# A change to a kernel

A Trainium2 kernel in raw Bass. Each change is traced through the code before it is run; then its result is given, and at the end why.

## The inputs

From the reference program:

~~~python
kernel_name = 'mk_decoder_preln_d1_seqx_r8_b0f0e4'
~~~

The reference program's inputs, by name, type and shape:

~~~text
x: float32 [64, 64, 128]
ctx_1024: float32 [64, 64, 128]
L0_attn_Wv: float32 [128, 128]
L0_attn_bv: float32 [128]
L0_attn_Wo: float32 [128, 128]
L0_attn_bo: float32 [128]
L0_ffn_router_w: float32 [7, 128]
L0_ffn_routing_bias: float32 [7]
L0_ffn_sw1: float32 [352, 128]
L0_ffn_sw2: float32 [128, 352]
L0_ffn_sw3: float32 [352, 128]
L0_ffn_ew1: float32 [7, 352, 128]
L0_ffn_ew2: float32 [7, 128, 352]
L0_ffn_ew3: float32 [7, 352, 128]
~~~

## The kernel

This version passes the check below. Parts that the changes do not touch are left out, as marked.

~~~python
from contextlib import ExitStack
import concourse.bass as bass
from concourse import mybir
P = 128
D = 128
S = 64
B = 64
H = 16
DK = D // H
NB = P // S
U = B // NB
G = 2
HG = H // G
HP = H // 2
E = 7
NE = E + 1
I = 352
NTOK = B * S
CH = 3
LAST = I - (CH - 1) * P
SLOTS = (NTOK + E * (P - 1)) // P
NROW = 4
HALF = D + 2
ROW = 2 * HALF
WT, TOK = D, D + 1
LATE = 25
EARLY = 4
SPLIT = 8
PATCHED = 4
RING = 8
CHUNK = 4
VW = 2 * 2 * DK
K_DIRECT = RING // CHUNK
NOWHERE = 1.0e6
EPS = 1e-5
KNEE = 8.0
Q_KNEE = 1.0 + 2.718281828459045 ** -KNEE
F32 = mybir.dt.float32
I32 = mybir.dt.int32
ALU = mybir.AluOpType
ACT = mybir.ActivationFunctionType
AX = mybir.AxisListType
def build(nc, x, ctxk, ctxv, wv, bv, wo, bo, rw, rb, wup, wdn, ident, hmask, tri, small, tokens, out):
    ctx = ExitStack()
    with ctx:
        def sb(name, shape, dt=F32):
            return ctx.enter_context(nc.sbuf_tensor(name, shape, dt))
        sems = {}
        def sem(name):
            if name not in sems:
                sems[name] = ctx.enter_context(nc.semaphore(name))
            return sems[name]
# ... lines 53 to 59 left out
        x_all = rows_all[:, :, HALF:HALF + D]
# ... lines 61 to 65 left out
        wup_sb = sb("wup_sb", [P, NE, 2 * I])
        wdn_sb = sb("wdn_sb", [P, NE, CH, D])
# ... lines 68 to 80 left out
        tri_sb = sb("tri_sb", [P, 2, P])
# ... lines 82 to 86 left out
        nowhere_row = sb("nowhere_row", [P, ROW])
# ... lines 88 to 95 left out
        NORM = {"s": 0, "p": 1, "x": 2}
# ... lines 97 to 110 left out
        psum = ctx.enter_context(nc.psum_tensor("psum", [P, 8, 512], F32))
        bank = [psum[:, i, :] for i in range(8)]
# ... lines 113 to 136 left out
        e1 = {n: sb(f"e1_{n}", [P, E]) for n in ("n", "tiles", "ctiles")}
        se_cmp = sb("se_cmp", [P, SLOTS, E])
        se_f = sb("se_f", [P, SLOTS])
        slot_expert = sb("slot_expert", [P, SLOTS], I32)
        ps_pre, ps_tot = bank[4][:, 0:E * U], bank[4][:, E * U:2 * E * U]
        load = lambda eng, dst, src, name: eng.dma_start(dst, src).then_inc(sem(name), 16)
        sums_of = lambda v, h2: v[S * h2:S * (h2 + 1), :].rearrange("p (a s e) -> p a s e", s=2, e=2 * DK)[
            :, :, 1, DK * h2:DK * (h2 + 1)]
        def at(unit):
            return unit + 1
        def steps(eng, body, n, head, tail, turn=2):
            for t in range(head):
                body(t, t % turn)
            with eng.Fori(0, (n - head - tail) // turn) as i:
                for k in range(turn):
                    body(i * turn + (head + k), (head + k) % turn)
            for t in range(n - tail, n):
                body(t, t % turn)
        LAG = {"norm": 0, "xT": 0, "proj": 1, "S_s": 1, "soft_s": 2, "out": 3, "xb": 3, "q": 4, "pv_x": 5, "on_x": 6, "st_x": 7}
        LAST_LAG = max(LAG.values())
        px_turn = lambda t: t + 1
        HT_BATCHES = [range(4 * n, 4 * n + 4) for n in range(7)] + [range(28, 30), range(30, 31), range(31, 32)]
        FIRST_HT = 33
        LAST_FULL = U + LAG["soft_s"]
        def phase_a(body, first=0, last=U + LAST_LAG):
            for t in range(first, last):
                u = {k: t - d for k, d in LAG.items()}
                body(t, u, lambda k: 0 <= u[k] < U)
        def wait_apart(eng, *waits):
            waits = [(name, value if isinstance(value, int) else eng.snap(eng.to_reg(value))) for name, value in waits]
            eng.wait_ge(sem("ready"), 1)
            for name, value in waits:
                eng.wait_ge(sem(name), value)
        def expert_of(s, engine):
            return nc.values_load_multi_w_load_instructions(
                slot_expert[0:1, s:s + 1] if isinstance(s, int) else slot_expert[0:1, bass.ds(s, 1)],
                engines=[engine], min_val=0, max_val=E - 1,
                skip_runtime_bounds_check_because="a count of 0/1 comparisons, clamped to E - 1 by DVE")[1][0]
        def early_unit(u):
            return isinstance(u, int) and u < 2
        def first_unit(u):
            return isinstance(u, int) and u < 1
        block = ctx.enter_context(nc.Block())
        o_dram = nc.dram_tensor("attention_out", (U, NB, H, S, DK), F32, kind="Internal").ap()
        o_rows = o_dram.rearrange("u b h q d -> (u b h q d)").rearrange("(u p c) -> u p c", p=P, c=D)
        hs_dram = nc.dram_tensor("sorted_rows", (SLOTS * P, ROW), F32, kind="Internal").ap()
        hs_halves = hs_dram.rearrange("r (k c) -> (r k) c", k=2)
        hs_tiles = hs_dram.rearrange("(s p) c -> p s c", p=P)
        kpack = nc.dram_tensor("cross_keys", (S, U, NB, D), F32, kind="Internal").ap()
        xv = x.rearrange("(u p) d -> p u d", p=P)
        @block.sync
        def _(sp):
# ... lines 189 to 198 left out
            def cross_keys(c, heads):
                units = slice(CHUNK * c, CHUNK * (c + 1))
                place = slice(CHUNK * (c % 2), CHUNK * (c % 2 + 1))
                for g in range(G):
                    for h in heads:
                        rows = slice(S * g + DK * h, S * g + DK * (h + 1))
                        if c >= K_DIRECT:
                            load(sp, kx[rows, place, :, h, :].rearrange("p u b k -> p (u b) k"),
                                 kpack[DK * h:DK * (h + 1), units, :, S * g:S * (g + 1)].rearrange("p u b k -> p (u b) k"),
                                 f"l_kx{c % 2}")
                            continue
                        for b in range(NB):
                            load(sp, kx[rows, place, b, h, :], ctxk[S * b + DK * h:S * b + DK * (h + 1), units, S * g:S * (g + 1)],
                                 f"l_kx{c % 2}")
            def cross_values(u):
                if u >= RING:
                    sp.wait_ge(sem("x_pv"), G * (u - RING + 1))
                for h2 in range(2):
                    rows = slice(S * h2, S * (h2 + 1))
                    load(sp, vx[rows, u % RING, :].rearrange("p (a e) -> p a e", e=VW)[:, :, DK * h2:DK * (h2 + 1)],
                         ctxv[rows, u, :].rearrange("p (a d) -> p a d", d=DK), f"l_vx{u % RING}")
            def keys(c, q, half):
                if c < 2 and q == 0 and half == 0:
                    sp.wait_ge(sem(f"kx_zero{c}"), 1)
                if c >= 2 and q == 0 and half == 0:
                    sp.wait_ge(sem("x_sc"), CHUNK * (c - 1))
                    sp.wait_ge(sem(f"k_packed{c // 2}"), 16 * NB)
                cross_keys(c, (2 * q + half,))
            def body(t, u, live):
                if live("out"):
                    sp.wait_ge(sem("s_on"), at(u["out"]))
                    for b in range(NB):
                        load(sp, o_dram[u["out"], b, :, :, :].rearrange("h q d -> q h d"),
                             on["s"][S * b:S * (b + 1), :, :, :].rearrange("p a c d -> p (a c) d"), "s_out")
                if 0 <= t - 2 < U:
                    if t == 2:
                        sp.wait_ge(sem("vx_ready"), 2)
                    cross_values(t - 2)
                if live("out"):
                    sp.wait_ge(sem("s_out"), 16 * NB * at(u["out"]))
                    if u["out"] >= 2:
                        sp.wait_ge(sem("s_oT"), at(u["out"]) - 2)
                    load(sp, orow[u["out"] % 2][:], o_rows[u["out"], :, :], f"w_rows{u['out'] % 2}")
                if t < U:
                    keys(t // CHUNK, t % CHUNK, 0)
                    keys(t // CHUNK, t % CHUNK, 1)
                for tile in prefill_of_step(t):
                    load(sp, hs_tiles[:, tile, :], nowhere_row[:, :], "prefilled")
                if t == U - 6:
                    load(sp, rb_sb[:], rb.partition_broadcast(P), "l_router")
                if t == U - 5:
                    load(sp, small_sb[:], small.partition_broadcast(P), "l_router")
                if t == U - 3:
                    load(sp, tok_sb[:], tokens, "l_router")
                if t == U - 2:
                    load(sp, tri_sb[:], tri, "l_router")
            def prefill_of_step(t):
                first, last = [min(max(s - 3, 0), U - 3) + min(max(s - 14, 0), SLOTS - U + 3) for s in (t, t + 1)]
                return range(first, last)
            sp.wait_ge(sem("nowhere"), 3)
            phase_a(body)
            sp.wait_ge(sem("b_sent"), 16 * LATE)
            sp.wait_ge(sem("h_sent"), 16 * (U - LATE))
            for s in range(SPLIT):
                if s >= 2:
                    sp.wait_ge(sem(f"c_row{s % 2}"), 16 * (s // 2))
                load(sp, hs_all[:, s, 0:HALF], hs_tiles[:, s, 0:HALF], f"c_row{s % 2}")
            sp.wait_ge(sem("x_sent"), 16 * (U - LATE))
# ... lines 267 to 275 left out
        N_FIRST, N_SECOND, N_ROUTER = 16 * 4, 16 * 3, 16 * 4
        V_UNIT = 16 * 2
        N_WEIGHT = 9
        def keys_landed(c):
            return sum(16 * H * (1 if d >= K_DIRECT else NB) for d in range(c % 2, c + 1, 2))
        @block.gpsimd
        def _(pool):
            nc.gpsimd.memset(mhalf[:], -0.5).then_inc(sem("ready"), 1)
            nc.gpsimd.memset(zero[:], 0.0).then_inc(sem("zeroed"), 1)
            for i in range(2):
                nc.gpsimd.memset(mv[i][:], 1.0).then_inc(sem("mv_set"), 1)
            nc.gpsimd.memset(nowhere_row[:, 0:TOK], 0.0).then_inc(sem("nowhere"), 1)
            nc.gpsimd.memset(nowhere_row[:, HALF:ROW], 0.0).then_inc(sem("nowhere"), 1)
            nc.gpsimd.memset(nowhere_row[:, TOK:HALF], NOWHERE).then_inc(sem("nowhere"), 1)
            nc.gpsimd.memset(et["pad"][:], 0.0).then_inc(sem("pad_zero"), 1)
            nc.gpsimd.memset(rows_all[:, :, HALF + D:ROW], 0.0).then_inc(sem("row_ends"), 1)
            pool.wait_ge(sem("row_ends"), 1)
            for i in range(2):
# ... lines 294 to 300 left out
            def normed(k, t, u, dst, free):
                i = t % 2
                if free is not None and u >= 1:
                    pool.wait_ge(sem(free), u)
                nc.gpsimd.tensor_scalar(dst, x_all[:, u, :], nmean[i][:, NORM[k]:NORM[k] + 1], rs[i][:, NORM[k]:NORM[k] + 1],
                                        ALU.add, ALU.mult).then_inc(sem(f"{k}_xn"), 1)
            def body(t, u, live):
# ... lines 308 to 326 left out
                if live("xb"):
                    if u["xb"] == 0:
                        pool.wait_ge(sem("obias"), 1)
                    pool.wait_ge(sem("p_xn"), at(u["xb"]))
                    nc.gpsimd.tensor_tensor(x_all[:, u["xb"], :], x_all[:, u["xb"], :], obias[:], ALU.add).then_inc(sem("p_xb"), 1)
                if live("q"):
                    pool.wait_ge(sem("s_mv"), at(u["q"]))
# ... lines 334 to 343 left out
                if live("proj"):
# ... lines 345 to 347 left out
                    nc.gpsimd.tensor_tensor(
                        k_s[:], pT[:].rearrange("p (b k) -> p b k", b=NB).unsqueeze(2).broadcast_to([P, NB, HG, S]),
                        hmask_sb[:, 0:HG].unsqueeze(1).unsqueeze(3).broadcast_to([P, NB, HG, S]), ALU.mult).then_inc(sem("s_khd"), 1)
                if live("norm") or live("st_x"):
                    pool.wait_ge(sem("px_rs"), px_turn(t))
# ... lines 353 to 364 left out
                if live("st_x"):
                    normed("x", t, u["st_x"], h_all[:, u["st_x"], :], None)
                if t == 2:
                    nc.gpsimd.memset(wdn_sb[0:P - LAST, :, CH - 1, :], 0.0).then_inc(sem("overlap_zero"), 1)
                    pool.wait_ge(sem("overlap_zero"), 1)
            phase_a(body)
            pool.wait_ge(sem("prefilled"), 16 * SLOTS)
            for n in range(EARLY):
                g = gT[n % 2][:].rearrange("p c q -> p (c q)")
                pool.wait_ge(sem("f_act"), at(n))
                pool.wait_ge(sem("up_out"), at(n))
                nc.gpsimd.tensor_tensor(g, g, early_up[n % 2], ALU.mult).then_inc(sem("early_g"), 1)
            pool.wait_ge(sem("x_xn"), U)
            pool.wait_ge(sem("weight_steps"), N_WEIGHT)
            pool.wait_ge(sem("placed"), 3)
            def scatter(table, where, n, rows, name):
                pool.indirect_dma_start(
                    out=table, out_offset=bass.IndirectOffsetOnAxis(ap=where[:, n:n + 1], axis=0),
                    in_=rows, in_offset=None).then_inc(sem(name), 16)
            def pause(k):
                if k >= 1:
                    pool.wait_ge(sem("paused"), k)
                nc.gpsimd.memset(rest, 0.0).then_inc(sem("paused"), 1)
# ... lines 388 to 397 left out
            def put_rows(p):
                pool.indirect_dma_start(
                    out=out, out_offset=bass.IndirectOffsetOnAxis(ap=token[p][:, 0:1], axis=0),
                    in_=yrow[p][:, :], in_offset=None,
                    bounds_check=NTOK - 1, oob_is_err=False).then_inc(sem(f"c_put{p}"), 16)
            def put(s, p):
                wait_apart(pool, ("f_y", at(s + U)))
                put_rows(p)
            for s in range(PATCHED):
                pool.wait_ge(sem("f_y"), at(s + U))
                pool.wait_ge(sem(f"c_x{s}"), 16)
                nc.gpsimd.tensor_tensor(yrow[s][:], yrow[s][:], hs_all[:, s, HALF:HALF + D], ALU.add).then_inc(sem("patched"), 1)
                pool.wait_ge(sem("patched"), s + 1)
                put_rows(s)
# ... lines 412 to 419 left out
        def _(pe):
            def keep_clock(n, into):
                for _ in range(n):
                    nc.tensor.matmul(into[:, 0:2 * P], nowhere_row[:, 0:P], nowhere_row[:, 0:2 * P], start=True, stop=True)
# ... lines 424 to 427 left out
            def scores(k, u, q, keys):
                if u >= 1:
                    pe.wait_ge(sem(f"{k}_prT"), G * u)
                for g, b in ((0, 0), (1, 1), (0, 1), (1, 0)):
                    last = nc.tensor.matmul(ps_s[k][g][S * b:S * (b + 1), :], q[S * g:S * (g + 1), S * b:S * (b + 1)],
                                            keys[S * g:S * (g + 1), b, :, :].rearrange("p h k -> p (h k)"),
                                            start=True, stop=True)
                last.then_inc(sem(f"{k}_sc"), 1)
            def turn(k, u, g):
                pe.wait_ge(sem(f"{k}_exp"), G * u + g + 1)
                for i in range(4):
                    last = nc.tensor.transpose(ps_s[k][g][:, i * P:(i + 1) * P],
                                               pr[k][:, g, 2 * i:2 * i + 2, :].rearrange("p h k -> p (h k)"), id_sb[:])
                last.then_inc(sem(f"{k}_turn"), 1)
            def weigh(k, u, g, values):
                pe.wait_ge(sem(f"{k}_prT"), G * u + g + 1)
                if g == 0 and u >= 1:
                    pe.wait_ge(sem(f"{k}_on"), u)
                for b in range(NB):
                    for i in range(4):
                        pair = NB * (4 * g + i) + b
                        last = nc.tensor.matmul(ps_wT[k][VW * i:VW * (i + 1), g, S * b:S * (b + 1)],
                                                values[:, VW * pair:VW * (pair + 1)],
                                                prT[k][:, g, i, S * b:S * (b + 1)], start=True, stop=True,
                                                tile_position=(0, VW * i))
                last.then_inc(sem(f"{k}_pv"), 1)
            def turn_back(k, u):
                pe.wait_ge(sem(f"{k}_oe"), at(u))
                for g in range(G):
                    last = nc.tensor.transpose(ps_w[k][:, P * g:P * (g + 1)], oT[k][:, g, :], id_sb[:])
                last.then_inc(sem(f"{k}_ot"), 1)
            def turn_rows(n):
                if n >= 2:
                    pe.wait_ge(sem("r_hTall"), n - 1)
                pe.wait_ge(sem("x_xn"), HT_BATCHES[n][-1] + 1)
                for k, unit in enumerate(HT_BATCHES[n]):
                    last = nc.tensor.transpose(bank[n % 2][:, P * k:P * (k + 1)], h_all[:, unit, :], id_sb[:])
                last.then_inc(sem("r_hT"), 1)
            def route(n):
                pe.wait_ge(sem("r_hTall"), n + 1)
                for unit in HT_BATCHES[n]:
                    nc.tensor.matmul(ps_r[:, unit, :], hT_all[:, unit, :], rw_sb[:], start=True, stop=True).then_inc(sem("r_r"), 1)
            def query(u):
                pe.wait_ge(sem("s_xn"), at(u))
                nc.tensor.transpose(ps_qT, xn["s"][:], id_sb[:]).then_inc(sem("s_qT"), 1)
            def cross_scores(u):
                if u % CHUNK == 0:
                    pe.wait_ge(sem(f"l_kx{u // CHUNK % 2}"), keys_landed(u // CHUNK))
                pe.wait_ge(sem("x_q"), at(u))
                scores("x", u, qT, kx[:, u % RING, :, :, :])
            def cross_weighed(u):
                pe.wait_ge(sem(f"l_vx{u % RING}"), V_UNIT * (u // RING + 1))
                weigh("x", u, 0, vx[:, u % RING, :])
                weigh("x", u, 1, vx[:, u % RING, :])
            def turn_output(u):
                pe.wait_ge(sem(f"w_rows{u % 2}"), 16 * (u // 2 + 1))
                if u == 0:
                    pe.wait_ge(sem("obias"), 1)
                if u >= 1:
                    pe.wait_ge(sem("x_q"), u)
                nc.tensor.transpose(ps_oT, orow[u % 2][:], id_sb[:]).then_inc(sem("s_oT"), 1)
            def project(u):
                pe.wait_ge(sem("s_onT"), at(u))
                nc.tensor.matmul(ps_wo, onT[:], wo_sb[:], start=True, stop=True).then_inc(sem("s_wo"), 1)
            def body(t, u, live):
                if live("q"):
                    query(u["q"])
                if live("proj"):
                    pe.wait_ge(sem("p_xnT"), at(u["proj"]))
                    for b in range(NB):
                        for j in range(4):
                            h2, k = j // 2, S * b + VW * (j % 2)
                            last = nc.tensor.matmul(
                                ps_v[VW * j:VW * (j + 1), S * b:S * (b + 1)], xnT[:, k:k + VW],
                                wv_sb[:].rearrange("p (a c d) -> p c a d", a=HP, c=2)[:, h2, :, :], start=True, stop=True,
                                tile_position=(0, VW * j))
                    last.then_inc(sem("p_pv"), 1)
                    for j in range(4):
                        rows = slice(VW * j, VW * (j + 1))
                        last = nc.tensor.matmul(ps_pT[rows, :], wv_sb[:, rows], xnT[:], start=True, stop=True, tile_position=(0, VW * j))
                    last.then_inc(sem("p_p"), 1)
                if t in (2, 3):
                    keep_clock(4, bank[3])
                if live("on_x"):
                    turn_back("x", u["on_x"])
                if live("q"):
                    cross_scores(u["q"])
                if live("soft_s"):
                    turn("s", u["soft_s"], 0)
# ... lines 517 to 550 left out
                    pe.wait_ge(sem("l_second"), N_SECOND)
                    pe.wait_ge(sem("bvrows"), 1)
                    nc.tensor.matmul(ps_bias, bvrows_sb[:], wo_sb[:], start=True, stop=True).then_inc(sem("bias"), 1)
            phase_a(body, last=LAST_FULL)
            query(U - 2)
            turn_back("x", U - 4)
            cross_scores(U - 2)
            cross_weighed(U - 3)
            route(0)
            turn_rows(2)
            turn_output(U - 1)
            project(U - 1)
            turn("x", U - 2, 0)
            turn("x", U - 2, 1)
            turn_rows(3)
            query(U - 1)
            turn_back("x", U - 3)
            cross_scores(U - 1)
            cross_weighed(U - 2)
            route(1)
            turn_rows(4)
            route(2)
            turn("x", U - 1, 0)
            turn("x", U - 1, 1)
            turn_back("x", U - 2)
            route(3)
            cross_weighed(U - 1)
            turn_rows(5)
            turn_back("x", U - 1)
            route(4)
            turn_rows(6)
            route(5)
            turn_rows(7)
            route(6)
            turn_rows(8)
            route(7)
            turn_rows(9)
            route(8)
            route(9)
            pe.wait_ge(sem("l_w"), 16 * (2 * NE + 4 * CH))
            pe.wait_ge(sem("overlap_zero"), 1)
            pe.wait_ge(sem("r_hTall"), len(HT_BATCHES))
            def up(n, p, weights, tokens):
                for ps, first, done in ((ps_gate, 0, "f_gate"), (ps_up, I, "f_up")):
                    for c in range(CH):
                        start = first + min(c * P, I - P)
                        last = nc.tensor.matmul(ps[p][:, c * P:(c + 1) * P], weights[:, start:start + P], tokens,
                                                start=True, stop=True)
                    last.then_inc(sem(done), 1)
            def down(n, p, expert):
                if isinstance(n, int) and n < EARLY:
                    pe.wait_ge(sem("early_g"), at(n))
                else:
                    pe.wait_ge(sem("f_g"), at(n) - EARLY)
                if isinstance(n, int) and 2 <= n < EARLY + 2:
                    pe.wait_ge(sem("y_out"), at(n) - 2)
                elif not early_unit(n):
                    pe.wait_ge(sem("f_y"), at(n) - 2)
                for c in range(CH):
                    last = nc.tensor.matmul(ps_y[p], gT[p][:, c, :], wdn_sb[:, expert, c, :], start=(c == 0), stop=(c == CH - 1))
                last.then_inc(sem("f_down"), 1)
            def shared_up(n, p):
                up(n, p, wup_sb[:, E, :], hT_all[:, n, :])
            def shared(n, p):
                down(n, p, E)
                shared_up(n + 2, p)
            def early_bank(n):
                pe.wait_ge(sem("f_act"), at(n) - 2)
                pe.wait_ge(sem("up_out"), at(n) - 2)
# ... lines 620 to 622 left out
            shared_up(2, 0)
            pe.wait_ge(sem("l_router"), N_ROUTER)
            pe.wait_ge(sem("chosen"), 1)
            by_et = rt["oh"][:].rearrange("p u e -> p e u")
            nc.tensor.matmul(ps_pre, tri_sb[:, 0, :], by_et, start=True, stop=True)
            nc.tensor.matmul(ps_tot, tri_sb[:, 1, :], by_et, start=True, stop=True).then_inc(sem("counted"), 1)
            for n in range(EARLY):
                down(n, n % 2, E)
# ... lines 631 to 640 left out
            def to_hT(s, p):
                pe.wait_ge(sem("c_fx"), at(s))
                if not early_unit(s):
                    pe.wait_ge(sem("f_hT"), at(s) - 2)
                nc.tensor.transpose(ps_fhT[p], fx[p][:], id_sb[:]).then_inc(sem("c_hT"), 1)
            def routed_up(s, p):
                pe.wait_ge(sem("c_w"), at(s))
                pe.wait_ge(sem("f_hT"), at(s))
                up(s + U, p, wtile[p][:], fhT[p][:])
            def routed(s, p):
                tail = isinstance(s, int)
                down(s + U, p, expert_of(s, mybir.EngineType.PE))
                if not (tail and s + 3 >= SLOTS):
                    to_hT(s + 3, 1 - p)
                if not (tail and s + 2 >= SLOTS):
                    routed_up(s + 2, p)
            pe.wait_ge(sem("experts"), 1)
            to_hT(0, 0)
            to_hT(1, 1)
            down(U - 2, 0, E)
            routed_up(0, 0)
            down(U - 1, 1, E)
            to_hT(2, 0)
            routed_up(1, 1)
            steps(pe, routed, SLOTS, 2, 4)
        @block.scalar
        def _(act):
            act.wait_ge(sem("zeroed"), 1)
            vx_all, kx_second = ring[:, RING * NB * HG * S:], kx[:, CHUNK:RING, :, :, :].rearrange("p u b h k -> p (u b h k)")
            nc.scalar.copy(vx_all, zero[:, 0:1].broadcast_to([P, RING * 4 * P])).then_inc(sem("vx_zero"), 1)
            act.wait_ge(sem("ready"), 1)
            nc.scalar.activation(warm[:], mhalf[:, 0:1], ACT.Exp)
            act.wait_ge(sem("v_ones"), 4)
            def exp(k, t, u, g):
                act.wait_ge(sem(f"{k}_sub"), G * u + g + 1)
                if k == "x":
                    act.wait_ge(sem("s_rs"), at(u))
                nc.scalar.activation(pr[k][:, g, :, :], pr[k][:, g, :, :], ACT.Exp,
                                     scale=rs[t % 2][:, 0:1] if k == "x" else float(DK) ** -0.5).then_inc(sem(f"{k}_exp"), 1)
            def turned(k, u, g):
                act.wait_ge(sem(f"{k}_turn"), G * u + g + 1)
                if u >= 1:
                    act.wait_ge(sem(f"{k}_pv"), G * (u - 1) + g + 1)
                nc.scalar.copy(prT[k][:, g, :, :].rearrange("p i q -> p (i q)"), ps_s[k][g]).then_inc(sem(f"{k}_prT"), 1)
            def evicted(k, u):
                act.wait_ge(sem(f"{k}_pv"), G * at(u))
                if u >= 1:
                    act.wait_ge(sem(f"{k}_ot"), u)
                nc.scalar.copy(oT[k][:], ps_wT[k]).then_inc(sem(f"{k}_oe"), 1)
            def bulk_of_step(t):
                if t in (2, 6, 10, 14, 18, 22):
                    load(act, x_all[:, t + 6:t + 10, :], xv[:, t + 6:t + 10, :], f"l_x{t + 6}")
                if t in (3, 4, 7, 8, 11, 12):
                    c, b = t // 4 + 1 - (t % 4 == 0), (t + 1) % 4
                    units = slice(RING * c, RING * (c + 1))
                    load(act, kpack[:, units, b, :], ctxk[S * b:S * (b + 1), units, :], f"k_packed{c}")
                if 9 <= t < 9 + 2 * NE:
                    e, half = (t - 9) // 2, slice(I * ((t - 9) % 2), I * ((t - 9) % 2 + 1))
                    load(act, wup_sb[:, e, half], wup[:, e, half], "l_w")
                if 19 <= t < 19 + 4 * CH:
                    c, experts = (t - 19) // 4, slice(2 * ((t - 19) % 4), 2 * ((t - 19) % 4 + 1))
                    rows = slice(0 if c < CH - 1 else P - LAST, P)
                    load(act, wdn_sb[rows, experts, c, :], wdn[experts, c * P:min((c + 1) * P, I), :].rearrange("e i c -> i e c"), "l_w")
            def turned_rows(n):
                act.wait_ge(sem("r_hT"), n + 1)
                units = HT_BATCHES[n]
                nc.scalar.copy(hT_all[:, units[0]:units[-1] + 1, :].rearrange("p u d -> p (u d)"),
                               bank[n % 2][:, 0:P * len(units)]).then_inc(sem("r_hTall"), 1)
            def query(u):
                act.wait_ge(sem("s_qT"), at(u))
                if u >= 1:
                    act.wait_ge(sem("x_sc"), u)
                nc.scalar.copy(qT[:], ps_qT).then_inc(sem("x_q"), 1)
            def output(u):
                act.wait_ge(sem("s_oT"), at(u))
                if u >= 1:
                    act.wait_ge(sem("s_wo"), u)
                nc.scalar.copy(onT[:], ps_oT).then_inc(sem("s_onT"), 1)
            def body(t, u, live):
                if live("pv_x"):
                    turned("x", u["pv_x"], 0)
                    turned("x", u["pv_x"], 1)
                if live("q"):
                    query(u["q"])
                if live("proj"):
                    act.wait_ge(sem("p_p"), at(u["proj"]))
                    act.wait_ge(sem("p_pv"), at(u["proj"]))
                    if u["proj"] >= 1:
                        act.wait_ge(sem("s_khd"), u["proj"])
                        act.wait_ge(sem("s_sc"), u["proj"])
                    nc.scalar.activation(pT[:], ps_pT, ACT.Identity, bias=bv_sb[:, 0:1]).then_inc(sem("p_pT"), 1)
                if live("soft_s"):
                    exp("s", t, u["soft_s"], 0)
                    exp("s", t, u["soft_s"], 1)
                if live("proj"):
                    if u["proj"] >= 2:
                        act.wait_ge(sem("s_pv"), G * (u["proj"] - 1))
                    for h2 in range(2):
                        rows = slice(S * h2, S * (h2 + 1))
                        last = nc.scalar.copy(v_s[u["proj"] % 2][rows, :].rearrange("p (a b e) -> p b a e", a=HP, b=NB)[:, :, :, DK * h2:DK * (h2 + 1)],
                                              ps_v[rows, :].rearrange("p (b a d) -> p b a d", a=HP, b=NB))
                    last.then_inc(sem("p_v"), 1)
                if live("soft_s"):
                    turned("s", u["soft_s"], 0)
                    turned("s", u["soft_s"], 1)
                bulk_of_step(t)
                if live("pv_x"):
                    evicted("x", u["pv_x"])
                if live("soft_s"):
                    evicted("s", u["soft_s"])
                if live("out"):
                    output(u["out"])
                if live("q"):
                    exp("x", t, u["q"], 0)
                if live("xT"):
                    act.wait_ge(sem("p_xT"), at(u["xT"]))
                    if u["xT"] >= 1:
                        act.wait_ge(sem("p_p"), u["xT"])
                        act.wait_ge(sem("p_pv"), u["xT"])
                    nc.scalar.copy(xnT[:], ps_xT).then_inc(sem("p_xnT"), 1)
                if t == 1:
                    act.wait_ge(sem("vx_zero"), 1)
                    for h2 in range(2):
                        ones = sums_of(vx[:, :, :].rearrange("p u c -> p (u c)"), h2)
                        nc.scalar.activation(ones, zero[S * h2:S * (h2 + 1), 0:1].unsqueeze(2).broadcast_to(list(ones.shape)),
                                             ACT.Exp).then_inc(sem("vx_ready"), 1)
                if t == 2:
                    nc.scalar.copy(kx_second, zero[:, 0:1].broadcast_to([P, CHUNK * NB * HG * S])).then_inc(sem("kx_zero1"), 1)
                if live("q"):
                    exp("x", t, u["q"], 1)
# ... lines 771 to 786 left out
            evicted("x", U - 2)
            turned_rows(4)
            exp("x", step[U - 1], U - 1, 0)
            exp("x", step[U - 1], U - 1, 1)
            turned("x", U - 1, 0)
            turned("x", U - 1, 1)
            turned_rows(5)
            evicted("x", U - 1)
            for n in range(6, len(HT_BATCHES)):
                turned_rows(n)
            def silu(n, p):
                act.wait_ge(sem("f_gate"), at(n))
                if not early_unit(n):
                    act.wait_ge(sem("f_down"), at(n) - 2)
                nc.scalar.activation(gT[p][:].rearrange("p c q -> p (c q)"), ps_gate[p][:, 0:CH * P],
                                     ACT.Silu).then_inc(sem("f_act"), 1)
            act.wait_ge(sem("clipped"), 1)
            nc.scalar.activation(rt["q"][:], rt["cl"][:], ACT.Exp, scale=-1.0).then_inc(sem("exped"), 1)
            def up_out(n, p):
                act.wait_ge(sem("f_up"), at(n))
                if n >= 2:
                    act.wait_ge(sem("early_g"), at(n) - 2)
                nc.scalar.copy(early_up[p], ps_up[p][:, 0:CH * P]).then_inc(sem("up_out"), 1)
            def y_out(n, p):
                act.wait_ge(sem("f_down"), at(n))
                nc.scalar.copy(early_y[n], ps_y[p]).then_inc(sem("y_out"), 1)
# ... lines 813 to 823 left out
            def tile_weights(s, p):
                if not early_unit(s):
                    act.wait_ge(sem("f_up"), at(s + U) - 2)
                nc.scalar.copy(wtile[p][:], wup_sb[:, expert_of(s, mybir.EngineType.Activation), :]).then_inc(sem("c_w"), 1)
            def routed_hT(s, p):
                act.wait_ge(sem("c_hT"), at(s))
                if not early_unit(s):
                    act.wait_ge(sem("f_up"), at(s + U) - 2)
                nc.scalar.copy(fhT[p][:], ps_fhT[p]).then_inc(sem("f_hT"), 1)
            def routed(s, p):
                if not (isinstance(s, int) and s + 1 >= SLOTS):
                    silu(s + (U + 1), 1 - p)
                if not (isinstance(s, int) and s + 3 >= SLOTS):
                    routed_hT(s + 3, 1 - p)
                    tile_weights(s + 3, 1 - p)
            act.wait_ge(sem("experts"), 1)
            tile_weights(0, 0)
            silu(U - 2, 0)
            tile_weights(1, 1)
            silu(U - 1, 1)
            routed_hT(0, 0)
            routed_hT(1, 1)
            silu(U, 0)
# ... lines 847 to 850 left out
        def _(dve):
            done = [0]
            def link(ins):
                done[0] += 1
                ins.then_inc(sem("chain"), 1)
                dve.wait_ge(sem("chain"), done[0])
            def moments(k, u):
                if u >= 1:
                    dve.wait_ge(sem(f"{k}_mv"), u)
                nc.vector.bn_stats(st[k][:], x_all[:, u, :]).then_inc(sem(f"{k}_st"), 1)
            def mean_variance(k, t, u):
                dve.wait_ge(sem(f"{k}_st"), at(u))
                dve.wait_ge(sem("mv_set"), 2)
                if k == "s" and u >= 2:
                    dve.wait_ge(sem("s_ve"), u - 1)
                    dve.wait_ge(sem("s_xn"), u - 1)
                if k != "s" and t >= 2:
                    dve.wait_ge(sem("px_ve"), px_turn(t - 2))
                    dve.wait_ge(sem("px_mean"), px_turn(t - 2))
                nc.vector.bn_aggr(mv[t % 2][:, NORM[k], :], st[k][:]).then_inc(sem(f"{k}_mv"), 1)
            def scores_of(k, g):
                return ps_s[k][g].rearrange("p (h k) -> p h k", h=HG)
            both = lambda k: (psum[:, 0:2, :] if k == "s" else psum[:, 2:4, :]).rearrange("p g (h k) -> p g h k", h=HG)
            def maxima(k, u):
                dve.wait_ge(sem(f"{k}_sc"), at(u))
                nc.vector.tensor_reduce(mx[k][:], both(k), AX.X, ALU.max).then_inc(sem(f"{k}_mx"), G)
            def soften_both(k, u):
                dve.wait_ge(sem(f"{k}_mx"), G * at(u))
                if u >= 1:
                    dve.wait_ge(sem(f"{k}_turn"), G * u)
                nc.vector.tensor_tensor(pr[k][:], both(k), mx[k][:].unsqueeze(3).broadcast_to([P, G, HG, S]),
                                        ALU.subtract).then_inc(sem(f"{k}_sub"), G)
            def soften(k, u, g):
                dve.wait_ge(sem(f"{k}_mx"), G * u + g + 1)
                if u >= 1:
                    dve.wait_ge(sem(f"{k}_turn"), G * (u - 1) + g + 1)
                nc.vector.tensor_tensor(pr[k][:, g, :, :], scores_of(k, g), mx[k][:, g, :].unsqueeze(2).broadcast_to([P, HG, S]),
                                        ALU.subtract).then_inc(sem(f"{k}_sub"), 1)
            weighed = lambda k: ps_w[k].rearrange("p (a s c d) -> p a s c d", a=HP, s=2, c=2)
            def invert(k, u):
                dve.wait_ge(sem(f"{k}_ot"), at(u))
                nc.vector.reciprocal(rden[k][:], weighed(k)[:, :, 1, :, 0]).then_inc(sem(f"{k}_rden"), 1)
            def normalise(k, u):
                dve.wait_ge(sem(f"{k}_rden"), at(u))
                if k == "s" and u >= 1:
                    dve.wait_ge(sem("s_out"), 16 * NB * u)
                if k == "x" and u >= 1:
                    dve.wait_ge(sem("x_x"), u)
                nc.vector.tensor_tensor(on[k][:], weighed(k)[:, :, 0, :, :], rden[k][:].unsqueeze(3).broadcast_to([P, HP, 2, DK]),
                                        ALU.mult).then_inc(sem(f"{k}_on"), 1)
            X_LOADS = {0: "l_x0", 2: "l_x1", 8: "l_x8", 12: "l_x12", 16: "l_x16", 20: "l_x20", 24: "l_x24", 28: "l_x28"}
            def body(t, u, live):
                if live("st_x"):
                    dve.wait_ge(sem("x_x"), at(u["st_x"]))
                    moments("x", u["st_x"])
                if live("norm"):
                    if u["norm"] in X_LOADS:
                        dve.wait_ge(sem(X_LOADS[u["norm"]]), 16)
                    moments("p", u["norm"])
                if live("out"):
                    invert("s", u["out"])
                    normalise("s", u["out"])
                if live("q"):
                    dve.wait_ge(sem("p_xb"), at(u["q"]))
                    dve.wait_ge(sem("s_wo"), at(u["q"]))
                    nc.vector.tensor_tensor(x_all[:, u["q"], :], ps_wo, x_all[:, u["q"], :], ALU.add).then_inc(sem("s_x"), 1)
                if live("st_x"):
                    mean_variance("x", t, u["st_x"])
                if live("q"):
                    dve.wait_ge(sem("s_x"), at(u["q"]))
                    moments("s", u["q"])
                if live("norm"):
                    mean_variance("p", t, u["norm"])
                if live("q"):
                    mean_variance("s", t, u["q"])
                if live("soft_s"):
                    maxima("s", u["soft_s"])
                    soften("s", u["soft_s"], 0)
                    soften("s", u["soft_s"], 1)
                if live("on_x"):
                    invert("x", u["on_x"])
                    normalise("x", u["on_x"])
                if live("q"):
                    maxima("x", u["q"])
                    soften_both("x", u["q"])
                if t == 1:
                    nc.vector.memset(kx[:, 0:CHUNK, :, :, :], 0.0).then_inc(sem("kx_zero0"), 1)
                    dve.wait_ge(sem("l_first"), N_FIRST)
                    dve.wait_ge(sem("l_bv"), 16)
                    link(nc.vector.tensor_reduce(dmask[:], id_sb[:].rearrange("p (h d) -> p d h", d=DK), AX.X, ALU.add))
                    link(nc.vector.tensor_tensor(bvall_sb[:].rearrange("p (h d) -> p h d", d=DK),
                                                 bvall_sb[:].rearrange("p (h d) -> p h d", d=DK),
                                                 dmask[:, :].unsqueeze(1).broadcast_to([P, H, DK]), ALU.mult))
                    link(nc.vector.tensor_reduce(bvh[:], bvall_sb[:].rearrange("p (h d) -> p h d", d=DK), AX.X, ALU.add))
                    nc.vector.tensor_copy(bvrows_sb[:].rearrange("p (b h r) -> p b h r", b=NB, h=H),
                                          bvh[:, :].unsqueeze(1).unsqueeze(3).broadcast_to([P, NB, H, S // H])).then_inc(sem("bvrows"), 1)
                if t == 2:
                    dve.wait_ge(sem("l_second"), N_SECOND)
                    dve.wait_ge(sem("bias"), 1)
                    nc.vector.tensor_tensor(obias[:], ps_bias, bo_sb[:], ALU.add).then_inc(sem("obias"), 1)
            phase_a(body)
            def gated(n, p):
                dve.wait_ge(sem("f_act"), at(n))
                dve.wait_ge(sem("f_up"), at(n))
                g = gT[p][:].rearrange("p c q -> p (c q)")
                nc.vector.tensor_tensor(g, g, ps_up[p][:, 0:CH * P], ALU.mult).then_inc(sem("f_g"), 1)
            def shared_row(n, p):
                early = isinstance(n, int) and n < EARLY
                dve.wait_ge(sem("y_out" if early else "f_down"), at(n))
                nc.vector.scalar_tensor_tensor(
                    x_all[:, n, :], early_y[n] if early else ps_y[p], r1["c1"][:, n:n + 1] if isinstance(n, int) else r1["c1"][:, bass.ds(n, 1)],
                    x_all[:, n, :], ALU.mult, ALU.add).then_inc(sem("f_y"), 1)
            def b_step(n, k):
                gated(n + 1, (k + 1) % 2)
                if not first_unit(n):
                    shared_row(n - 1, (k - 1) % 2)
# ... lines 967 to 969 left out
            dve.wait_ge(sem("l_router"), N_ROUTER)
# ... lines 971 to 1020 left out
            PEEL = 6
# ... lines 1022 to 1033 left out
            nc.vector.tensor_scalar(slot_expert[:], se_f[:], float(E - 1), None, ALU.min).then_inc(sem("experts"), 1)
# ... lines 1035 to 1037 left out
            def routed_in(s, p, landed):
                dve.wait_ge(sem(f"c_row{p}"), landed)
                if not early_unit(s):
                    dve.wait_ge(sem("c_hT"), at(s) - 2)
                nc.vector.tensor_copy(fx[p][:], hs_all[:, s, 0:D]).then_inc(sem("c_fx"), 1)
# ... lines 1043 to 1055 left out
            def c_step(s, k, landed, put):
                if not (isinstance(s, int) and s + 1 >= SLOTS):
                    gated(s + (U + 1), (k + 1) % 2)
                if landed is not None:
                    routed_in(s + 4, k % 2, landed)
                if not first_unit(s):
                    routed_row(s - 1, (k - 1) % 2, (k - 1) % NROW, put)
# ... lines 1063 to 1070 left out
            CPEEL = 10
# ... lines 1072 to 1080 left out
def kernel(**inputs):
# ... lines 1082 to 1106 left out
    aps = [nc.dram_tensor(k, v.shape, mybir.dt.from_np(v.dtype), kind="ExternalInput").ap() for k, v in arrays.items()]
    out = nc.dram_tensor("out", (NTOK, D), F32, kind="ExternalOutput").ap()
# ... lines 1109 to 1112 left out
~~~

## The check

Each version is built for the chip and then run in the instruction-level simulator with its race detector on. The run must end, and the outputs must be finite and agree with the reference within bounds. A version can fail by a data race, a semaphore race, a deadlock, NaN or inf, wrong values, a read of memory that it has not written, or a refusal by the build. The simulator fills memory that was never written with NaN and refuses most reads of bytes that still belong to an earlier tile.

## Change 1, to the kernel above

~~~diff
--- before.py
+++ after.py
@@ -140,6 +140,9 @@
         slot_expert = sb("slot_expert", [P, SLOTS], I32)
         ps_pre, ps_tot = bank[4][:, 0:E * U], bank[4][:, E * U:2 * E * U]
         load = lambda eng, dst, src, name: eng.dma_start(dst, src).then_inc(sem(name), 16)
+        def down_weights(eng, c, experts, name):
+            rows = slice(0 if c < CH - 1 else P - LAST, P)
+            load(eng, wdn_sb[rows, experts, c, :], wdn[experts, c * P:min((c + 1) * P, I), :].rearrange("e i c -> i e c"), name)
         sums_of = lambda v, h2: v[S * h2:S * (h2 + 1), :].rearrange("p (a s e) -> p a s e", s=2, e=2 * DK)[
             :, :, 1, DK * h2:DK * (h2 + 1)]
         def at(unit):
@@ -222,7 +225,7 @@
                     sp.wait_ge(sem(f"kx_zero{c}"), 1)
                 if c >= 2 and q == 0 and half == 0:
                     sp.wait_ge(sem("x_sc"), CHUNK * (c - 1))
-                    sp.wait_ge(sem(f"k_packed{c // 2}"), 16 * NB)
+                    sp.wait_ge(sem(f"k_packed{c // 2}"), 16 * NB * 2)
                 cross_keys(c, (2 * q + half,))
             def body(t, u, live):
                 if live("out"):
@@ -243,20 +246,26 @@
                     keys(t // CHUNK, t % CHUNK, 0)
                     keys(t // CHUNK, t % CHUNK, 1)
                 for tile in prefill_of_step(t):
-                    load(sp, hs_tiles[:, tile, :], nowhere_row[:, :], "prefilled")
-                if t == U - 6:
+                    load(sp, hs_tiles[:, tile, 0:HALF], nowhere_row[:, 0:HALF], "prefilled")
+                if t == U - 4:
                     load(sp, rb_sb[:], rb.partition_broadcast(P), "l_router")
-                if t == U - 5:
+                if t == U - 3:
                     load(sp, small_sb[:], small.partition_broadcast(P), "l_router")
-                if t == U - 3:
+                if t == U - 2:
                     load(sp, tok_sb[:], tokens, "l_router")
-                if t == U - 2:
-                    load(sp, tri_sb[:], tri, "l_router")
             def prefill_of_step(t):
                 first, last = [min(max(s - 3, 0), U - 3) + min(max(s - 14, 0), SLOTS - U + 3) for s in (t, t + 1)]
                 return range(first, last)
             sp.wait_ge(sem("nowhere"), 3)
             phase_a(body)
+            load(sp, tri_sb[:], tri, "l_router")
+            for first, last in ((0, 10), (10, 20), (20, 30), (30, SLOTS)):
+                load(sp, hs_tiles[:, first:last, HALF:ROW],
+                     nowhere_row[:, HALF:ROW].unsqueeze(1).broadcast_to([P, last - first, HALF]), "prefilled")
+            for e in range(E):
+                load(sp, wup_sb[:, e, :], wup[:, e, :], "l_w")
+            for c in range(CH):
+                down_weights(sp, c, slice(0, E), "l_w")
             sp.wait_ge(sem("b_sent"), 16 * LATE)
             sp.wait_ge(sem("h_sent"), 16 * (U - LATE))
             for s in range(SPLIT):
@@ -368,7 +377,7 @@
                     nc.gpsimd.memset(wdn_sb[0:P - LAST, :, CH - 1, :], 0.0).then_inc(sem("overlap_zero"), 1)
                     pool.wait_ge(sem("overlap_zero"), 1)
             phase_a(body)
-            pool.wait_ge(sem("prefilled"), 16 * SLOTS)
+            pool.wait_ge(sem("prefilled"), 16 * (SLOTS + 4))
             for n in range(EARLY):
                 g = gT[n % 2][:].rearrange("p c q -> p (c q)")
                 pool.wait_ge(sem("f_act"), at(n))
@@ -463,9 +472,9 @@
                 for k, unit in enumerate(HT_BATCHES[n]):
                     last = nc.tensor.transpose(bank[n % 2][:, P * k:P * (k + 1)], h_all[:, unit, :], id_sb[:])
                 last.then_inc(sem("r_hT"), 1)
-            def route(n):
+            def route(n, half=None):
                 pe.wait_ge(sem("r_hTall"), n + 1)
-                for unit in HT_BATCHES[n]:
+                for unit in HT_BATCHES[n] if half is None else HT_BATCHES[n][2 * half:2 * half + 2]:
                     nc.tensor.matmul(ps_r[:, unit, :], hT_all[:, unit, :], rw_sb[:], start=True, stop=True).then_inc(sem("r_r"), 1)
             def query(u):
                 pe.wait_ge(sem("s_xn"), at(u))
@@ -506,8 +515,8 @@
                         rows = slice(VW * j, VW * (j + 1))
                         last = nc.tensor.matmul(ps_pT[rows, :], wv_sb[:, rows], xnT[:], start=True, stop=True, tile_position=(0, VW * j))
                     last.then_inc(sem("p_p"), 1)
-                if t in (2, 3):
-                    keep_clock(4, bank[3])
+                if t in (1, 2, 3):
+                    keep_clock(1 if t == 1 else 4, bank[3])
                 if live("on_x"):
                     turn_back("x", u["on_x"])
                 if live("q"):
@@ -554,40 +563,42 @@
             phase_a(body, last=LAST_FULL)
             query(U - 2)
             turn_back("x", U - 4)
+            route(0, 0)
             cross_scores(U - 2)
             cross_weighed(U - 3)
-            route(0)
+            route(0, 1)
+            route(1, 0)
             turn_rows(2)
             turn_output(U - 1)
+            route(1, 1)
             project(U - 1)
+            turn_rows(3)
             turn("x", U - 2, 0)
             turn("x", U - 2, 1)
-            turn_rows(3)
             query(U - 1)
             turn_back("x", U - 3)
+            route(2, 0)
             cross_scores(U - 1)
             cross_weighed(U - 2)
-            route(1)
+            route(2, 1)
             turn_rows(4)
-            route(2)
+            route(3, 0)
+            route(3, 1)
             turn("x", U - 1, 0)
             turn("x", U - 1, 1)
             turn_back("x", U - 2)
-            route(3)
+            route(4, 0)
             cross_weighed(U - 1)
-            turn_rows(5)
+            route(4, 1)
             turn_back("x", U - 1)
-            route(4)
-            turn_rows(6)
-            route(5)
-            turn_rows(7)
-            route(6)
+            for n in range(5, 8):
+                turn_rows(n)
+                route(n)
             turn_rows(8)
-            route(7)
             turn_rows(9)
             route(8)
             route(9)
-            pe.wait_ge(sem("l_w"), 16 * (2 * NE + 4 * CH))
+            pe.wait_ge(sem("l_shared"), 16 * (2 + CH))
             pe.wait_ge(sem("overlap_zero"), 1)
             pe.wait_ge(sem("r_hTall"), len(HT_BATCHES))
             def up(n, p, weights, tokens):
@@ -655,6 +666,7 @@
                 if not (tail and s + 2 >= SLOTS):
                     routed_up(s + 2, p)
             pe.wait_ge(sem("experts"), 1)
+            pe.wait_ge(sem("l_w"), 16 * (E + CH))
             to_hT(0, 0)
             to_hT(1, 1)
             down(U - 2, 0, E)
@@ -688,19 +700,19 @@
                     act.wait_ge(sem(f"{k}_ot"), u)
                 nc.scalar.copy(oT[k][:], ps_wT[k]).then_inc(sem(f"{k}_oe"), 1)
             def bulk_of_step(t):
-                if t in (2, 6, 10, 14, 18, 22):
-                    load(act, x_all[:, t + 6:t + 10, :], xv[:, t + 6:t + 10, :], f"l_x{t + 6}")
-                if t in (3, 4, 7, 8, 11, 12):
-                    c, b = t // 4 + 1 - (t % 4 == 0), (t + 1) % 4
-                    units = slice(RING * c, RING * (c + 1))
+                x_steps, k_steps = (6, 7, 8, 9, 10, 15, 16, 17, 18, 23, 24, 25), (2, 3, 4, 5, 11, 12, 13, 14, 19, 20, 21, 22)
+                if t in x_steps:
+                    first = RING + 2 * x_steps.index(t)
+                    load(act, x_all[:, first:first + 2, :], xv[:, first:first + 2, :], f"l_x{first // 4 * 4}")
+                if t in k_steps:
+                    c, b, half = k_steps.index(t) // 4 + 1, k_steps.index(t) // 2 % 2, k_steps.index(t) % 2
+                    units = slice(RING * c + CHUNK * half, RING * c + CHUNK * (half + 1))
                     load(act, kpack[:, units, b, :], ctxk[S * b:S * (b + 1), units, :], f"k_packed{c}")
-                if 9 <= t < 9 + 2 * NE:
-                    e, half = (t - 9) // 2, slice(I * ((t - 9) % 2), I * ((t - 9) % 2 + 1))
-                    load(act, wup_sb[:, e, half], wup[:, e, half], "l_w")
-                if 19 <= t < 19 + 4 * CH:
-                    c, experts = (t - 19) // 4, slice(2 * ((t - 19) % 4), 2 * ((t - 19) % 4 + 1))
-                    rows = slice(0 if c < CH - 1 else P - LAST, P)
-                    load(act, wdn_sb[rows, experts, c, :], wdn[experts, c * P:min((c + 1) * P, I), :].rearrange("e i c -> i e c"), "l_w")
+                if t in (26, 27):
+                    half = slice(I * (t - 26), I * (t - 25))
+                    load(act, wup_sb[:, E, half], wup[:, E, half], "l_shared")
+                if t in (28, 29, 30):
+                    down_weights(act, t - 28, slice(E, NE), "l_shared")
             def turned_rows(n):
                 act.wait_ge(sem("r_hT"), n + 1)
                 units = HT_BATCHES[n]
@@ -790,9 +802,8 @@
             exp("x", step[U - 1], U - 1, 1)
             turned("x", U - 1, 0)
             turned("x", U - 1, 1)
-            turned_rows(5)
             evicted("x", U - 1)
-            for n in range(6, len(HT_BATCHES)):
+            for n in range(5, len(HT_BATCHES)):
                 turned_rows(n)
             def silu(n, p):
                 act.wait_ge(sem("f_gate"), at(n))
@@ -837,6 +848,7 @@
                     routed_hT(s + 3, 1 - p)
                     tile_weights(s + 3, 1 - p)
             act.wait_ge(sem("experts"), 1)
+            act.wait_ge(sem("l_w"), 16 * (E + CH))
             tile_weights(0, 0)
             silu(U - 2, 0)
             tile_weights(1, 1)
@@ -898,14 +910,14 @@
                     dve.wait_ge(sem("x_x"), u)
                 nc.vector.tensor_tensor(on[k][:], weighed(k)[:, :, 0, :, :], rden[k][:].unsqueeze(3).broadcast_to([P, HP, 2, DK]),
                                         ALU.mult).then_inc(sem(f"{k}_on"), 1)
-            X_LOADS = {0: "l_x0", 2: "l_x1", 8: "l_x8", 12: "l_x12", 16: "l_x16", 20: "l_x20", 24: "l_x24", 28: "l_x28"}
+            X_LOADS = {0: ("l_x0", 16), 2: ("l_x1", 16), **{n: (f"l_x{n}", 32) for n in range(RING, U, 4)}}
             def body(t, u, live):
                 if live("st_x"):
                     dve.wait_ge(sem("x_x"), at(u["st_x"]))
                     moments("x", u["st_x"])
                 if live("norm"):
                     if u["norm"] in X_LOADS:
-                        dve.wait_ge(sem(X_LOADS[u["norm"]]), 16)
+                        dve.wait_ge(sem(X_LOADS[u["norm"]][0]), X_LOADS[u["norm"]][1])
                     moments("p", u["norm"])
                 if live("out"):
                     invert("s", u["out"])
~~~

### Trace

1. The hunks, in order:
   - `down_weights`: new DMA helper for `wdn_sb[rows, experts, c, :]`.
   - `keys`: `k_packed` target changes from 32 to 64.
   - Sync body: prefill writes only columns 0:130. The `rb`, `small` and `tok` loads shift steps, and `tri` moves behind `phase_a`.
   - Sync tail: four broadcast prefills of columns 130:260, seven `wup_sb` loads and three `wdn_sb` loads on `l_w`.
   - Pool: `prefilled` target becomes `16 * (SLOTS + 4)`.
   - PE: `route` gains halves, `keep_clock` gains a call at t=1, and the tail is reordered. It waits on `l_shared` for 80, and on `l_w` for 160 after `experts`.
   - ACT: new step lists, shared weights on `l_shared`, `turned_rows(5)` moved behind `evicted("x", U - 1)`, and an `l_w` wait.
   - DVE: the `X_LOADS` waits from unit 8 on become 32.

2. Constants: NB=2, U=32, RING=8, CHUNK=4, E=7, NE=8, CH=3, LAST=96, and SLOTS=(4096+889)//128=38. HALF=130 and ROW=260.

3. Do the x loads cover units 8 to 31 in time? `first = RING + 2 * index` gives 8 at t=6, 10 at t=7, 12 at t=8, 14 at t=9, 16 at t=10 and 18 at t=15. It continues with 20 and 22 at t=16, 17, then 24 and 26 at t=18, 23, then 28 and 30 at t=24, 25. `first // 4 * 4` names 8, 8, 12, 12 and so on to 28, 28. Each name collects 32, exactly the DVE wait. Full sums are awaited, so partial engine counts cannot satisfy a wait early. Each pair is issued before the step that reads it, the tightest being t=15 for unit 16 and t=23 for unit 24. Nothing is missing.

4. Keys: for indices 0 to 3 (t=2..5), c=1, b=0,0,1,1 and half=0,1,0,1, which gives units 8:12 and 12:16 for both batches. The middle group, t=11..14, packs 16:24. The last, t=19..22, packs 24:32. Each semaphore reaches 4·16=64, which is `16 * NB * 2`. Sync reads chunk 2 at t=8, chunk 4 at t=16 and chunk 6 at t=24, all after the issuing steps. The odd chunks rely on the same complete count. Closed by `sp.wait_ge(sem(f"k_packed{c // 2}"), 16 * NB * 2)`.

5. Is every prefilled row written? `prefill_of_step` at s=39 ends at 29+9=38, so 38 first-half DMAs are made. The second halves cover 0:10, 10:20, 20:30 and 30:38. The total is 42·16=672, the Pool target. The source repeats through a zero step, which the Trainium skill's DMA page permits for a source; each destination element is named once. Columns 0:129 hold zeros, column 129 holds NOWHERE, and 130:260 hold zeros, under `sp.wait_ge(sem("nowhere"), 3)`. The new halves are issued before Sync waits for `b_sent`, so Pool's wait does not form a cycle. The `scatter` definition stands behind Pool's wait.

6. Router constants: rb, small, tok and tri still give 64. The tri load is issued once Sync leaves `phase_a`. The last Sync output is unit 31 at t=34, and its remaining waits need nothing from after the router wait. PE uses `tri_sb` only after `l_router` reaches 64.

7. Shared weights: t=26 and 27 load columns 0:352 and 352:704 of expert 7. Steps 28, 29 and 30 load its three down chunks. The sum is 5·16=80, equal to `16 * (2 + CH)`. For c=2, rows are 32:128 and the source is 256:352, 96 rows on each side. Rows 0:32 come from the Pool memset, and PE keeps the wait on `overlap_zero`.

8. Routed weights: seven full `wup` rows plus three down loads of experts 0:7 give 160. Can PE read an expert still in flight? Shared work reads expert 7 only, disjoint from experts 0:7. The first dynamic expert reads are `tile_weights(0, 0)` on ACT and the first `routed` on PE. Each engine has its own `l_w` wait at 160 before them. No printed line waits for the old 448. Sync issues all ten before waiting on the sends, so the waits can be met.

9. `keep_clock(1, bank[3])` at t=1: columns 0:256 of `nowhere_row` lie inside 260. PE has passed `p_xnT` ≥ 1, whose chain goes through a Pool normalisation placed behind the nowhere memsets. Completion across Pool cores is a concern the Trainium skill's GPSIMD page raises; any explicit PE wait on `nowhere` before it is not printed. The x scores first use banks 2 and 3 at t=4, and the output is never read. No DVE or ACT read of that bank at t=1 is printed. The placement of `ps_bias` is left out.

10. Route halves: slicing `range(0, 4)` by 0:2 and 2:4 gives two units each. Units 0 to 19 go through halves of batches 0 to 4, and batches 5 to 9 go whole. All 32 units are issued once, in rising order, so `r_r` counts keep their meaning.

11. Does the earlier `route(1, 0)` deadlock? It needs `r_hTall` ≥ 2 before `turn_output(U - 1)` and before `turn("x", U - 2, ...)`. Previously `turn_rows(3)` asked for that value later. It would stall only if ACT placed `turned_rows(1)` behind `output(U - 1)`. ACT lines 771 to 786 are left out, so that order stays unproved. Likewise `route(2, 0)` needs `r_hTall` ≥ 3 before `cross_scores(U - 1)`.

12. The printed tail of ACT: `evicted("x", U - 2)` needs `cross_weighed(U - 2)`, then `turned_rows(4)` needs `turn_rows(4)`; PE issues them in that order. `route(3, ·)` needs 4 and `route(4, ·)` needs 5, both available by then. PE issues `turn_back("x", U - 1)` before `turn_rows(5)`, and ACT now evicts unit 31 before `turned_rows(5)`. With the old ACT order this would cycle; the moved line removes it. The loop then alternates: `turn_rows(5)` needs 5, `route(5)` 6, `turn_rows(6)` 6, `route(6)` 7, `turn_rows(7)` 7, `route(7)` 8. `turn_rows(8)` needs 8 at most, and `turn_rows(9)` needs 8.

13. PSUM: the batches alternate banks 0 and 1, protected by `r_hTall` ≥ n-1. `route(1, 1)` now sits while ACT may read `ps_oT`. A conflict would need `ps_r` in that bank, and the placement is left out.

14. Weighing: every printed count and byte range agrees, and paired ACT and PE edits match. The riskiest new access is the routed-weight read behind deferred loads, closed by `act.wait_ge(sem("l_w"), 16 * (E + CH))` and its PE twin. The residual doubts are the ACT order and the `ps_r` bank, both in unseen lines. The forecast is a pass.

Verdict before the run: it passes the check (chance of passing: 82 in 100).

### Result

The version passed the check.

## Why change 1 passed

A near version produced NaN or inf:

~~~text
NonfiniteError: sorted_rows has 14040 nan elements, 84.375%
~~~

From that version to this one:

~~~diff
--- before.py
+++ after.py
@@ -260,4 +260,7 @@
             phase_a(body)
             load(sp, tri_sb[:], tri, "l_router")
+            for first, last in ((0, 10), (10, 20), (20, 30), (30, SLOTS)):
+                load(sp, hs_tiles[:, first:last, HALF:ROW],
+                     nowhere_row[:, HALF:ROW].unsqueeze(1).broadcast_to([P, last - first, HALF]), "prefilled")
             for e in range(E):
                 load(sp, wup_sb[:, e, :], wup[:, e, :], "l_w")
@@ -375,5 +378,5 @@
                     pool.wait_ge(sem("overlap_zero"), 1)
             phase_a(body)
-            pool.wait_ge(sem("prefilled"), 16 * SLOTS)
+            pool.wait_ge(sem("prefilled"), 16 * (SLOTS + 4))
             for n in range(EARLY):
                 g = gT[n % 2][:].rearrange("p c q -> p (c q)")
~~~

The split prefill is where this change could most easily break. The body now writes only `hs_tiles[:, tile, 0:HALF]`, so columns 130:260 of every slot depend on the four loads over `first:last` = 0:10, 10:20, 20:30 and 30:38. Together they cover all 38 slots with the zeros of `nowhere_row[:, HALF:ROW]`, and Pool waits for `16 * (SLOTS + 4)` = 672 before the printed `scatter` definition.

The near version has neither those loads nor the extra 64 in the wait. Its message fits exactly: 14040 / 0.84375 = 16640 = 128·130, one tile's half, and 14040 = 108·130. So 108 of 128 rows in that half were never written and 20 were. Likely the 20 hold sorted tokens and the 108 are padding. A whole-tile read would hold 33280 elements. The message does not name the reading instruction, and the lines that issue the second-half reads and the scatters are left out.

The rule comes from the stated check: never-written memory is filled with NaN. The wait matters separately: the DMA page says that two DMAs are not ordered without the completion semaphore, so a late zero write could replace a scattered row. A version with the loads and the old wait is not run.

On a chip. No chip run of this version is shown, and a pass in the simulator leaves that open.

The trace in hindsight. Step 5 decided it: it counted 38 first halves plus four covering second halves, 672 in all.

Step 11 is false in "It would stall only if ACT placed `turned_rows(1)` behind `output(U - 1)`". PE also issues `turn("x", U - 2, 0)` after `route(1, 0)`, so `turned("x", U - 2, 0)` ahead of `turned_rows(1)` would stall too.

Step 12 is false in "`turn_rows(5)` needs 5" and its 6 and 7 for batches 6 and 7. The wait is `n - 1`: 4, 5, 6, then 7 and 8 for batches 8 and 9.

Step 3 names t=15 and t=23 as tightest; t=7 for unit 8 ties.

Steps 9, 11 and 13 rest partly on left-out lines. The pass settles their ordering and bank doubts for the simulator only.

To carry over. When a change splits one prefill into parts, check that the parts together cover every row and column that later reads take, padding rows included, and that the wait before the overwriting scatters counts every part.
